# A change to a kernel

A Trainium2 kernel in Tile for eight cores. Each change is traced through the code before it is run; then its result is given, and at the end why.

## The inputs

From the reference program:

~~~python
kernel_name = 'mk_conv_seq_d4_conv_nchw16_498f11'
~~~

The reference program's inputs, by name, type and shape, before any split over the cores:

~~~text
x: bfloat16 [4, 16, 512, 512]
L0_conv_pos_w: bfloat16 [16, 1, 3, 3]
L0_conv_pos_b: bfloat16 [16]
L0_conv_alpha1: bfloat16 [1, 1, 16]
L0_conv_beta1: bfloat16 [1, 1, 16]
L0_conv_color1: bfloat16 [16, 16]
L0_conv_qkv_w: bfloat16 [48, 16]
L0_conv_qkv_b: bfloat16 [48]
L0_conv_proj_w: bfloat16 [16, 16]
L0_conv_proj_b: bfloat16 [16]
L0_conv_alpha2: bfloat16 [1, 1, 16]
L0_conv_beta2: bfloat16 [1, 1, 16]
L0_conv_color2: bfloat16 [16, 16]
L0_conv_fc1_w: bfloat16 [64, 16]
L0_conv_fc1_b: bfloat16 [64]
L0_conv_fc2_w: bfloat16 [16, 64]
L0_conv_fc2_b: bfloat16 [16]
L1_conv_weight: bfloat16 [16, 16, 3, 3]
L1_conv_gamma: bfloat16 [16]
L1_conv_beta: bfloat16 [16]
L2_conv_w1: bfloat16 [16, 16, 3, 3]
L2_conv_b1: bfloat16 [16]
L2_conv_w2: bfloat16 [16, 16, 3, 3]
L2_conv_b2: bfloat16 [16]
L3_conv_conv_w: bfloat16 [16, 16, 3, 3]
L3_conv_w1: bfloat16 [128, 16]
L3_conv_b1: bfloat16 [128]
L3_conv_w2: bfloat16 [16, 128]
L3_conv_b2: bfloat16 [16]
~~~

## The kernel

This version passes the check below. Parts that the changes do not touch are left out, as marked.

~~~python
import numpy as np
import concourse.bass as bass
import concourse.replica_groups as rg
from concourse import mybir
from concourse.libnrt import PhysicalAddress
F = mybir.ActivationFunctionType
A = mybir.AluOpType
bf = mybir.dt.bfloat16
f32 = mybir.dt.float32
# ... lines 10 to 16 stand in the diff
def const_tables():
    p = np.arange(128)
    j, c = p // 16, p % 16
    q = np.arange(128)
    jq, cq = q // 16, q % 16
    cols = {}
    cols["I"] = (p[:, None] == q[None]) * 1.0
    cols["MJ"] = (j[:, None] == jq[None]) * 1.0
    for h in range(2):
        cols[f"MV{h}"] = (j[:, None] == jq[None]) * (cq[None] // 8 == h)
    cols["AVG"] = (c[:, None] == cq[None]) / 64.0
    cols["MP"] = (j[:, None] % 2 == np.arange(2)[None]) * 1.0
    cols["HP"] = (p[:, None] // 64 == np.arange(2)[None]) * 1.0
    cols["KM"] = np.stack([(j % 2 == pp) * (c // 8 == h) for pp in range(2) for h in range(2)], 1)
    e = np.zeros((128, 48))
# ... lines 32 to 34 left out
    cols["E48"] = e
    cols["R16"] = (p[:, None] == cq[None]) * 1.0
    cols["R64"] = (p[:, None] == (q % 64)[None]) * 1.0
    cols["ONE"] = np.ones((128, 128))
    dr = p[:, None] // 16 - q[None] // 16
# ... lines 40 to 45 stand in the diff
    off, arrs, o = {}, [], 0
    for k, v in cols.items():
        off[k] = (o, v.shape[1])
        o += v.shape[1]
        arrs.append(np.asarray(v, np.float32))
    flags = np.zeros((8, 128, 4), np.float32)
    for r in range(8):
        half = r % 2
        tb = (p // 16) % 2
        flags[r, :, 0] = np.where(tb == 0, half, 1)
        flags[r, :, 1] = np.where(tb == 1, 1 - half, 1)
# ... lines 57 to 60 left out
def kernel(tc, ins, outs):
    nc = tc.nc
    V, S, T, G = nc.vector, nc.scalar, nc.tensor, nc.gpsimd
    out = outs[0]
    pid = nc.partition_id()
    half = pid % 2
# ... lines 67 to 70 left out
    ins = {k: v[:] for k, v in ins.items()}
    out = out[:]
    x = ins["x"]
    def dram(ap):
        return ap
# ... lines 76 to 81 stand in the diff
        nc.gpsimd.dma_start(out=FL[:], in_=flagd[:][bass.ds(pid, 1)].rearrange("o p f -> (o p) f"))
        Cb = cp.tile([128, tab.shape[1]], bf, name="Cb")
        def cst(k, dt=bf, rows=128):
            o, n = off[k]
            return (Cb if dt == bf else C32)[0:rows, o:o + n]
        lhT = cp.tile([128, 4, 3, 128], bf, name="lhT")
        lhH = cp.tile([96, 4, 128], bf, name="lhH")
        lqT = cp.tile([128, 3, 128], f16, name="lqT")
        lqH = cp.tile([96, 128], f16, name="lqH")
        wq = cp.tile([128, 128], bf, name="wq")
        wk = cp.tile([128, 128], bf, name="wk")
        wv = cp.tile([128, 2, 128], bf, name="wv")
# ... lines 94 to 104 left out
        KM = cst("KM", f32)
        E48 = cst("E48")
        def conv(pst, LT, LH, X, w, H, hw):
            for dx in range(3):
                T.matmul(pst, LT[:, dx, :], X[:, w, dx:dx + 512], start=dx == 0, stop=False)
            T.matmul(pst, LH, H[:, hw, :], start=False, stop=True)
        def halo(eng, H, X, w0, n, ring):
            def put(h0, o, r0, p0, m, dx):
                while m > 0:
                    k = min(m, ring - r0 % ring)
                    eng.dma_start(out=H[h0:h0 + 16, o:o + k, :], in_=X[p0:p0 + 16, r0 % ring:r0 % ring + k, dx:dx + 512])
                    o, r0, m = o + k, r0 + k, m - k
            for dx in range(3):
                a = max(w0, 1)
                if a < w0 + n:
                    put(32 * dx, a - w0, a - 1, 112, w0 + n - a, dx)
                b = min(w0 + n, 32)
                if b > w0:
# ... lines 123 to 141 stand in the diff
                return psM.tile([128, 512], f32, name="pm")
            Vt = [sc.tile([128, 8, 4, 48], bf, name=f"Vt{i}") for i in range(3)]
            for t in Vt:
# ... lines 145 to 155 stand in the diff
                G.memset(H[:, 0:n, 0:1], 0.0)
                G.memset(H[:, 0:n, 511:512], 0.0)
                def rows(r0, m):
                    return bass.ds(half * 248 + r0, m, step=8) if m > 1 else bass.ds(half * 248 + r0, 1)
                for r in range(8):
                    nc.sync.dma_start(out=X[16 * r:16 * r + 16, 0:n, 1:513], in_=x[0, :, rows(8 * w0 + r, n), :])
                for tb in range(2):
                    for dx in range(3):
                        h0 = 32 * dx + 16 * tb
                        dlo, dhi = max(0, 1 - dx), min(512, 513 - dx)
                        cs = slice(dlo + dx - 1, dhi + dx - 1)
                        wa = 0
                        if tb == 0 and k == 0:
                            nc.sync.dma_start(out=H[h0:h0 + 16, 0:1, dlo:dhi], in_=x[0, :, bass.ds(half * 247, 1), cs])
                            wa = 1
                        if tb == 1 and k == 4:
                            nc.sync.dma_start(out=H[h0:h0 + 16, 0:1, dlo:dhi], in_=x[0, :, bass.ds(half * 247 + 264, 1), cs])
# ... lines 173 to 178 stand in the diff
            def convw(k, w):
                X, H = XS[k]
                pm = pmt()
                conv(pm[:], lhT[:, 0], lhH[:, 0], X, w, H, w)
                V.scalar_tensor_tensor(x1As[k][:, w, :], pm[:], wr10[:, 9:10], X[:, w, 1:513], A.add, A.add)
            def to_b(k):
                a_move(k, x1d[k], x1As[k], True)
                fw = 512 if k < 4 else 64
                x1B = sp.tile([128, 4096], bf, name="x1B")
                b_move(k, x1d[k], x1B[:, 0:8 * fw], False)
                x1Bs[k] = x1B[:, 0:8 * fw].rearrange("p (r x) -> p r x", r=8)
            def reorder(k, hf):
# ... lines 191 to 198 left out
            def grp(b, i, k, hf, gi):
                o = Grp()
                o.b, o.i, o.k, o.hf, o.gi = b, i, k, hf, gi
                o.P = {}
                return o
            def xg(o):
                return x1ws[o.k, o.hf][:, 8 * o.gi:8 * o.gi + 8, :]
            def kmm(o):
                pm = pmt()
                T.matmul(pm[:], wk[:], xg(o).rearrange("p w m -> p (w m)"), start=True, stop=True)
                o.ks = sp.tile([128, 512], bf, name="ks")
                V.tensor_copy(o.ks[:], pm[:])
            def qmm(o):
                pm = pmt()
# ... lines 213 to 225 stand in the diff
                    o.vt = Vt[vcount[0] % 3]
                    vcount[0] += 1
                pm = pmt()
                for wi in range(4):
                    for h in range(2):
                        T.matmul(pm[64 * h:64 * h + 64, 128 * wi:128 * wi + 128], xg(o)[:, 4 * wb + wi, :], wv[:, h, :], start=True, stop=True)
                V.tensor_copy(o.vt[:, 4 * wb:4 * wb + 4, :, :].rearrange("p w t (z c) -> p w t z c", c=16)[:, :, :, 0:3:2, :],
                              pm[:].rearrange("p (w t z c) -> p w t z c", w=4, t=4, z=2))
# ... lines 234 to 245 left out
            def dd(o):
                o.pd = psO.tile([128, 512], f32, name="pd")
                for q in range(2):
                    for t in range(4):
                        T.matmul(o.pd[32 * t:32 * t + 32, :], E48[:, 16 * q:16 * q + 32], o.P[2 * (t // 2) + q][:, t % 2, :], start=q == 0, stop=q == 1)
            def pv(o):
                o.po = psO.tile([128, 512], f32, name="po")
                for w in range(8):
                    for q in range(2):
                        for t in range(4):
                            T.matmul(o.po[32 * t:32 * t + 32, 64 * w:64 * w + 64], o.vt[:, w, t, 16 * q:16 * q + 32],
                                     o.P[2 * (t // 2) + q][:, t % 2, 64 * w:64 * w + 64], start=q == 0, stop=q == 1)
            def lnr(o):
                o.l = sp.tile([128, 512], f32, name="ld_")
                S.activation(o.l[:], o.pd[:], F.Ln)
# ... lines 261 to 268 stand in the diff
            def proj(o):
                pm = pmt()
                T.matmul(pm[:], wp[:], o.o[:], start=True, stop=True)
                V.scalar_tensor_tensor(x2s[o.b][:, o.i, :], pm[:], bcol(1), xg(o).rearrange("p w m -> p (w m)"), A.add, A.add)
            def fc1(o):
                x2g = x2s[o.b][:, o.i, :]
                o.h1 = sp.tile([128, 4, 512], bf, name="h1")
                for tp in range(2):
                    un = psS.tile([128, 2, 512], f32, name="un")
                    for ti in range(2):
                        t = 2 * tp + ti
                        T.matmul(un[:, ti, :], wf1[32 * t:32 * t + 32].rearrange("p a b -> p (a b)"), x2g[32 * t:32 * t + 32, :], start=True, stop=True)
                    S.activation(o.h1[:, 2 * tp:2 * tp + 2, :], un[:], F.Gelu, bias=b1f[:, 0:1])
            def fc2(o):
                pf = psO.tile([128, 512], f32, name="po" if o.i % 2 else "pd")
                for t in range(4):
                    T.matmul(pf[32 * t:32 * t + 32, :], wf2[:].rearrange("p a b -> p (a b)"), o.h1[:, t, :], start=True, stop=True)
                vw = sp.tile([128, 512], bf, name="vw")
                V.scalar_tensor_tensor(vw[:], pf[:], bcol(2), x2s[o.b][:, o.i, :], A.add, A.add)
                V.tensor_reduce(mxs[:, o.n:o.n + 1], vw[:], AX, A.max, apply_absolute_value=True)
                k = o.k
                fw = 512 if k < 4 else 64
                if k not in vBs:
                    vBs[k] = sp.tile([128, 4096], bf, name="vB")
# ... lines 293 to 309 stand in the diff
                    o.P[u] = sp.tile([128, 2, 512], bf, name="Pt", bufs=6)
                for t in range(4):
                    un = psS.tile([128, 2, 512], f32, name="un")
                    for q in range(2):
                        for w in range(8):
                            T.matmul(un[64 * (w % 2):64 * (w % 2) + 64, q, 128 * (w // 2):128 * (w // 2) + 128], o.qs[32 * t:32 * t + 32, 64 * w:64 * w + 64],
                                     o.kz[32 * t:32 * t + 32, q, w].rearrange("p h m -> p (h m)"), start=True, stop=True)
                    u3 = un[:].rearrange("p q (a m) -> p (q a) m", m=64)
                    mx = sc.tile([128, 3, 16], f32, name="mx")
                    V.tensor_reduce(mx[:, 0, :], u3, AX, A.max)
                    e = sp.tile([128, 16, 64], f32, name="e", tag="h1")
                    V.tensor_tensor(e[:], u3, mx[:, 0, :].unsqueeze(2).to_broadcast([128, 16, 64]), A.subtract)
                    S.activation(e[:], e[:], F.Exp)
                    V.tensor_reduce(mx[:, 1, :], e[:], AX, A.add)
                    V.reciprocal(mx[:, 2, :], mx[:, 1, :])
                    pn = sp.tile([128, 2, 512], bf, name="Pt", bufs=6)
                    V.tensor_tensor(pn[:].rearrange("p q (a m) -> p (q a) m", m=64), e[:], mx[:, 2, :].unsqueeze(2).to_broadcast([128, 16, 64]), A.mult)
                    for q in range(2):
                        pm = pmt()
                        for wq in range(4):
# ... lines 330 to 338 stand in the diff
                                fw = 512 if o.k < 4 else 64
                                x1B = sp.tile([128, 4096], bf, name="x1B")
                                b_move(o.k, x1d[o.k], x1B[:, 0:8 * fw], False)
                                x1Bs[o.k] = x1B[:, 0:8 * fw].rearrange("p (r x) -> p r x", r=8)
                            reorder(o.k, o.hf)
                        qk(o)
                        vv(o, 0)
                        vv(o, 1)
                        safe(o)
                        pv(o)
# ... lines 349 to 356 stand in the diff
            flat = [o for bt in groups for o in bt]
            for i, o in enumerate(flat):
                o.n = i
            nsb = tc.no_sync_barrier
            wp_cm = tc.sbuf_pool(name="wprep", bufs=1)
            wp_ = wp_cm.__enter__()
            loads(0)
            def ld(name, shape, src, eng=nc.scalar):
                t = wp_.tile(shape, bf, name=name)
                eng.dma_start(out=t[:], in_=src[:])
                return t
# ... lines 368 to 375 stand in the diff
            for i, k in enumerate(CW):
                n = 9 if i == 0 else 144
                nc.scalar.dma_start(out=Wn[:, i, 0:n], in_=ins[k].rearrange("o i a b -> o (i a b)"))
# ... lines 379 to 425 left out
            def transpose(src, n, m, nm):
                p = ps([m, n])
                T.matmul(p, src[:], cst("I", bf, n)[:, 0:n], start=True, stop=True)
                tb = wp_.tile([m, n], bf, name=nm + "b")
# ... lines 430 to 506 left out
            def late_weights():
                wf = wp_.tile([16, 144], f32, name="wf")
                V.tensor_copy(wf[:], Wn[:, 4, :])
                wm = wp_.tile([16, 1], f32, name="wm")
# ... lines 511 to 548 left out
            def late_weights2():
                for cv in range(1, 5):
                    p = ps([128, 512])
                    for dx in range(3):
                        T.matmul(p[:, dx * 128:dx * 128 + 128], TT[:, cv, dx, :], cst("I"), start=True, stop=True)
                    T.matmul(p[0:96, 384:512], TH[:, cv, :], cst("I"), start=True, stop=True)
                    dT, dH = (lhT[:, cv], lhH[:, cv]) if cv < 4 else (lqT[:], lqH[:])
# ... lines 556 to 559 left out
                convw(1, w)
            to_b(1)
            loads(2)
# ... lines 563 to 569 stand in the diff
            def steps(o, prev, pp, nxt, nx2):
                scores(o, 0)
                nsb()
                while deferred:
                    deferred.pop(0)()
                    nsb()
# ... lines 576 to 581 stand in the diff
                    pv(prev)
                    nsb()
                if nxt:
                    vv(nxt, 0)
# ... lines 586 to 600 left out
                if pp:
                    proj(pp)
# ... lines 603 to 607 left out
            for b in range(4):
                x2s[b] = sp.tile([128, 9, 512], bf, name="x2c", bufs=1)
                G_ = groups[b]
                nsb()
                S.preload_act_table_set("natural_log_exp_and_others")
# ... lines 613 to 619 stand in the diff
                        reorder(b + 1, 0)
                    if i == 5 and b == 3:
                        reorder(4, 0)
                    steps(o, at(i - 1), at(i - 2), at(i + 1), at(i + 2))
                cv = b + 2
                ncv = CH[cv][1] if cv < 5 else 0
                z, y = G_[-1], G_[-2]
# ... lines 627 to 630 left out
                norm(y)
                nsb()
                pv(z)
# ... lines 634 to 655 stand in the diff
                        nsb()
                    if last:
                        fc2(last)
# ... lines 659 to 666 stand in the diff
                    last = o
                deferred.append(lambda o=last: fc2(o))
                if ncv >= L:
                    deferred.append(lambda cv=cv, w=ncv - 1: convw(cv, w))
                if ncv:
# ... lines 672 to 674 left out
                            loads(cv + 1)
                    deferred.append(fin)
                if b == 3:
# ... lines 678 to 731 stand in the diff
            sel = sl.tile([128, 2], f32, name="sel")
            V.tensor_scalar(sel[:], ag[:, 0, :], FL[:, 2:3], None, A.mult)
            V.scalar_tensor_tensor(sel[:], ag[:, 1, :], FL[:, 3:4], sel[:], A.mult, A.add)
            me = cp.tile([128, 2], f32, name="me")
            V.tensor_tensor(me[:, 0:1], sel[:, 0:1], Kc[:], A.add)
            V.scalar_tensor_tensor(me[:, 1:2], me[:, 0:1], me[:, 0:1], sel[:, 1:2], A.mult, A.add)
            meall = cp.tile([128, 8, 2], f32, name="meall")
            with tc.collective(replica_groups=GROUP, shared_outs=[meall[:]], sems=1) as cc:
                (recv,) = cc.sems
                cc.remote_dma_broadcast_einops(meall[:], me[:], remote_sem=recv, repeat="R p f -> S p R f")
                cc.wait_inc(recv, 16, acquire=[meall[:]])
            sm = sl.tile([128, 2], f32, name="sm")
            V.tensor_reduce(sm[:], meall[:].rearrange("p r f -> p f r"), AX, A.add)
            p = pl.tile([128, 512], f32, name="p")
            T.matmul(p[:, 0:2], cst("AVG", f32), sm[:], start=True, stop=True)
            g = sl.tile([128, 8], f32, name="g")
            V.tensor_copy(g[:, 0:2], p[:, 0:2])
            V.scalar_tensor_tensor(g[:, 2:3], g[:, 0:1], g[:, 0:1], g[:, 1:2], A.mult, A.subtract)
            V.scalar_tensor_tensor(g[:, 3:4], alpha[:], 1.0 / 127.0, wstep[:], A.mult, A.mult)
            V.scalar_tensor_tensor(g[:, 4:5], g[:, 3:4], g[:, 3:4], g[:, 2:3], A.mult, A.mult)
            V.tensor_scalar(g[:, 4:5], g[:, 4:5], -1.0, 0.0, A.mult, A.max)
            V.tensor_scalar(g[:, 4:5], g[:, 4:5], 1e-5, None, A.add)
            S.activation(g[:, 5:6], g[:, 4:5], F.Sqrt)
            V.reciprocal(g[:, 6:7], g[:, 5:6])
# ... lines 756 to 775 stand in the diff
                if w0 == 0:
# ... lines 777 to 793 stand in the diff
                p = pc.tile([128, 512], f32, name="pcv")
                conv(p[:], lhT[:, 2], lhH[:, 2], hm, w % RW, Hh, w - h0)
                V.scalar_tensor_tensor(x2[:, w % RW, 1:513], p[:], bcol(6), xL[:, w, 1:513], A.add, A.add)
            Y, PO, HH = {}, {}, {}
            def c3(w):
                Hh, h0 = HT[3, w]
                p = pc.tile([128, 512], f32, name="pcv")
                conv(p[:], lhT[:, 3], lhH[:, 3], x2, w % RW, Hh, w - h0)
                Y[w] = s2.tile([128, 512], bf, name="y3")
                S.copy(Y[w][:], p[:])
            def w1(w, q):
                uns = [pu.tile([128, 2, 512], f32, name="un2") for _ in range(2)]
                for t in range(4):
                    T.matmul(uns[t // 2][:, t % 2, :], w31[32 * t:32 * t + 32, q, :], Y[w][32 * t:32 * t + 32, :], start=True, stop=True)
                for tp in range(2):
                    h = s2.tile([128, 2, 512], bf, name="h3", bufs=6)
                    if tp == 0:
                        S.activation(h[:], uns[tp][:], F.Relu, bias=b31[:, 0:1])
                    else:
                        V.tensor_scalar(h[:], uns[tp][:], b31[:, 0:1], 0.0, A.add, A.max)
                    HH[w, q, tp] = h
            def w2(w):
                PO[w] = pw.tile([128, 512], f32, name="po2")
                for qq in range(2):
# ... lines 818 to 879 stand in the diff
                nsb()
# ... lines 881 to 894 stand in the diff
                        if wx >= 4 and wx % 4 == 0:
                            prep(st, X, wx - 4)
# ... lines 897 to 905 stand in the diff
~~~

## The check

Each version is built for the chip and then run in the instruction-level simulator with its race detector on. The run must end, and the outputs must be finite and agree with the reference within bounds. A version can fail by a data race, a semaphore race, a deadlock, NaN or inf, wrong values, a read of memory that it has not written, or a refusal by the build. The simulator fills memory that was never written with NaN and refuses most reads of bytes that still belong to an earlier tile. Tile gives a tile its slot at its first write; tiles of one tag take their slots in the order in which the code first writes them, while other ready work may be reordered; a deadlock over slots is found when the kernel is built.

## Change 1, to the kernel above

~~~diff
--- before.py
+++ after.py
@@ -10,7 +10,7 @@
 f16 = mybir.dt.float16
 AX = mybir.AxisListType.X
 GROUP = [list(range(8))]
-GUARD = 6000.0
+GUARD = 1850.0
 CH = [(0, 8), (8, 8), (16, 8), (24, 8), (32, 1)]
 def input_shard_spec():
     return {"x": (("core_a", "core_b"), None, None, None)}
@@ -40,6 +40,7 @@
     big = {}
     for dy in range(3):
         big[f"M{dy}"] = (dr == dy - 1) * (c[:, None] == cq[None])
+    cols["TB"] = np.stack([(p // 16) % 2 == 0, (p // 16) % 2 == 1], 1)
     hx, ht = p // 32, (p // 16) % 2
     big["HM"] = (c[:, None] == cq[None]) * np.where(ht[:, None] == 0, q[None] // 16 == 0, q[None] // 16 == 7) * (p[:, None] < 96)
     cols["SEL"] = (np.arange(9)[None] == (2 * ht * 3 + hx)[:, None]) * (p[:, None] < 96)
@@ -76,6 +77,13 @@
     with tc.sbuf_pool(name="const", bufs=1) as cp, tc.tile_pool(name="dr", bufs=1, space=bass.MemoryType.DRAM) as dp:
         x1d = [dp.tile([8, 16, 8, 512], bf, name=f"x1d{i}") for i in range(4)] + [dp.tile([8, 16, 8, 64], bf, name="x1d4")]
         vd = [dp.tile([8, 16, 8, 512], bf, name=f"vd{i}") for i in range(4)] + [dp.tile([8, 16, 8, 64], bf, name="vd4")]
+        mall = cp.tile([128, 8, 1], f32, name="mall")
+        alpha = cp.tile([128, 1], f32, name="alpha")
+        inv = cp.tile([128, 1], f32, name="inv")
+        scl = cp.tile([128, 2], f32, name="scl")
+        m1 = cp.tile([128, 1], f32, name="m1")
+        m2 = cp.tile([1, 1], f32, name="m2")
+        m3 = cp.tile([128, 1], f32, name="m3")
         C32 = cp.tile([128, tab.shape[1]], f32, name="C32")
         nc.scalar.dma_start(out=C32[:], in_=tabd[:])
         FL = cp.tile([128, 4], f32, name="FL")
@@ -123,19 +131,23 @@
                     put(32 * dx + 16, 0, w0 + 1, 0, b - w0, dx)
         def mv(d, s_, store):
             nc.sync.dma_start(out=d if store else s_, in_=s_ if store else d)
-        def a_move(k, d, t, store):
+        def a_move(k, d, t, store, x0=0, x1=512):
             for r in range(8):
                 if k < 4:
-                    mv(d[:, :, r, :].rearrange("w c x -> c w x"), t[16 * r:16 * r + 16, :, :], store)
+                    mv(d[:, :, r, x0:x1].rearrange("w c x -> c w x"), t[16 * r:16 * r + 16, :, x0:x1], store)
                 else:
                     mv(d[:, :, r, :].rearrange("j c x -> c j x"), t[16 * r:16 * r + 16, 0, :].rearrange("c (j x) -> c j x", j=8), store)
         def b_move(k, d, t, store):
             mv(d[:].rearrange("j c r x -> (j c) (r x)"), t, store)
-        vp_cm = tc.sbuf_pool(name="vp", bufs=1)
+        vp_cm = tc.sbuf_pool(name="vp", bufs=1, side="right")
         vp = vp_cm.__enter__()
-        vAll = vp.tile([128, 33, 512], bf, name="vAll")
-        vA = [vAll[:, w0:w0 + n, :] for w0, n in CH]
+        vAll = vp.tile([128, 33, 514], bf, name="vAll")
+        vA = [vAll[:, w0:w0 + n, 1:513] for w0, n in CH]
         mxs = vp.tile([128, 33], f32, name="mxs")
+        xh_cm = tc.sbuf_pool(name="xh", bufs=2, side="right")
+        xh = xh_cm.__enter__()
+        vh_cm = tc.sbuf_pool(name="vh", bufs=1, side="right")
+        vhs = []
         with tc.sbuf_pool(name="p1", bufs=2) as sp, tc.sbuf_pool(name="p1c", bufs=1) as sc, \
                 tc.psum_pool(name="psS", bufs=2) as psS, tc.psum_pool(name="psO", bufs=1) as psO, tc.psum_pool(name="psM", bufs=2) as psM:
             def pmt():
@@ -145,11 +157,11 @@
                 G.memset(t[:], 0.0)
             XS, x1As, x1Bs, x1ws, vBs, x2s = {}, {}, {}, {}, {}, {}
             acc = sc.tile([128, 512], f32, name="acc")
-            G.memset(acc[:], 0.0)
+            gm = sc.tile([128, 8], f32, name="gm")
             def loads(k):
                 w0, n = CH[k]
-                X = sp.tile([128, 8, 514], bf, name="X")
-                H = sp.tile([96, 8, 512], bf, name="H")
+                X = xh.tile([128, 8, 514], bf, name="X")
+                H = xh.tile([96, 8, 512], bf, name="H")
                 XS[k] = (X, H)
                 G.memset(X[:, 0:n, 0:1], 0.0)
                 G.memset(X[:, 0:n, 513:514], 0.0)
@@ -173,6 +185,20 @@
                             continue
                         nc.sync.dma_start(out=H[h0:h0 + 16, wa:n, dlo:dhi], in_=x[0, :, rows(8 * (w0 + wa) + (-1 if tb == 0 else 8), n - wa), cs])
                 x1As[k] = sp.tile([128, 8, 512], bf, name="x1A", bufs=1)
+            def vhalo(k):
+                vH = vhs[0]
+                eng = nc.gpsimd if k == 3 else nc.sync
+                w0 = CH[k][0]
+                for dx in range(3):
+                    dlo, dhi = max(0, 1 - dx), min(512, 513 - dx)
+                    cs = slice(dlo + dx - 1, dhi + dx - 1)
+                    top, bot = vH[32 * dx:32 * dx + 16], vH[32 * dx + 16:32 * dx + 32]
+                    if k == 4:
+                        eng.dma_start(out=bot[:, 31, dlo:dhi], in_=vA[4][0:16, 0, cs])
+                        continue
+                    eng.dma_start(out=top[:, w0 + 1:w0 + 9, dlo:dhi], in_=vd[k][:, :, 7, cs].rearrange("w c x -> c w x"))
+                    j0 = 1 if k == 0 else 0
+                    eng.dma_start(out=bot[:, w0 - 1 + j0:w0 + 7, dlo:dhi], in_=vd[k][j0:8, :, 0, cs].rearrange("w c x -> c w x"))
             def flagfix(k):
                 H = XS[k][1]
                 V.tensor_scalar(H[:, 0, :], H[:, 0, :], FL[0:96, k // 4:k // 4 + 1], None, A.mult)
@@ -213,13 +239,15 @@
                 T.matmul(pm[:], wq[:], xg(o).rearrange("p w m -> p (w m)"), start=True, stop=True)
                 o.qs = sp.tile([128, 512], bf, name="qs", bufs=3)
                 V.tensor_scalar(o.qs[:], pm[:], bcol(8), None, A.add)
+            def kzz(o):
                 o.kz = sp.tile([128, 2, 8, 2, 64], bf, name="kz", bufs=3)
                 for q in range(2):
                     for h in range(2):
-                        (G if q and h else V).tensor_scalar(o.kz[:, q, :, h, :], o.ks[:].rearrange("p (w m) -> p w m", w=8), KM[:, 2 * q + h:2 * q + h + 1], None, A.mult)
+                        V.tensor_scalar(o.kz[:, q, :, h, :], o.ks[:].rearrange("p (w m) -> p w m", w=8), KM[:, 2 * q + h:2 * q + h + 1], None, A.mult)
             def qk(o):
                 kmm(o)
                 qmm(o)
+                kzz(o)
             vcount = [0]
             def vv(o, wb):
                 if wb == 0:
@@ -261,8 +289,11 @@
             def rexp(o):
                 o.R = sp.tile([128, 512], f32, name="R")
                 S.activation(o.R[:], o.l[:], F.Exp, scale=-1.0)
-                G.tensor_tensor(o.l[:], o.l[:], o.l[:], A.mult)
-                G.tensor_tensor(acc[:], acc[:], o.l[:], A.add)
+                if o.i == 0:
+                    G.tensor_tensor(acc[:], o.l[:], o.l[:], A.mult)
+                else:
+                    G.tensor_tensor(o.l[:], o.l[:], o.l[:], A.mult)
+                    G.tensor_tensor(acc[:], acc[:], o.l[:], A.add)
             def norm(o):
                 o.o = sp.tile([128, 512], bf, name="o")
                 V.tensor_tensor(o.o[:], o.po[:], o.R[:], A.mult)
@@ -293,17 +324,24 @@
                 vBf = vBs[k][:, 0:8 * fw].rearrange("p (r x) -> p r x", r=8)
                 c0 = 256 * o.hf + 64 * o.gi
                 G.tensor_copy(vBf[:, :, c0:c0 + 64].rearrange("p r (w x) -> p w r x", x=8), vw[:].rearrange("p (w r x) -> p w r x", w=8, r=8))
-                if c0 + 64 == fw:
+                if k == 3 and o.gi == 3:
+                    x0 = 256 * o.hf
+                    mv(vd[k][:, :, :, x0:x0 + 256].rearrange("j c r x -> (j c) r x"), vBf[:, :, x0:x0 + 256], True)
+                    a_move(k, vd[k], vA[k], False, x0, x0 + 256)
+                    if o.hf:
+                        vhalo(k)
+                elif c0 + 64 == fw:
                     b_move(k, vd[k], vBs[k][:, 0:8 * fw], True)
                     a_move(k, vd[k], vA[k], False)
+                    if vhs:
+                        vhalo(k)
             def guard():
-                gm = sc.tile([128, 2], f32, name="gm")
-                V.tensor_reduce(gm[:, 0:1], acc[:], AX, A.max)
+                V.tensor_reduce(gm[:, 5:6], gm[:, 0:4], AX, A.max)
                 pm = pmt()
-                T.matmul(pm[0:1, 0:128], gm[:, 0:1], cst("I", f32), start=True, stop=True)
-                V.tensor_reduce(gm[0:1, 1:2], pm[0:1, 0:128], AX, A.max)
+                T.matmul(pm[0:1, 0:128], gm[:, 5:6], cst("I", f32), start=True, stop=True)
+                V.tensor_reduce(gm[0:1, 6:7], pm[0:1, 0:128], AX, A.max)
                 okf = sc.tile([1, 1], mybir.dt.int32, name="okf")
-                V.tensor_scalar(okf[:], gm[0:1, 1:2], GUARD, None, A.is_le)
+                V.tensor_scalar(okf[:], gm[0:1, 6:7], GUARD, None, A.is_le)
                 return okf
             def safe(o):
                 for u in range(4):
@@ -330,9 +368,10 @@
                             T.matmul(pm[:, 128 * wq:128 * wq + 128], pn[:, q, 128 * wq:128 * wq + 128], cst("I"), start=True, stop=True)
                         V.tensor_copy(o.P[2 * (t // 2) + q][:, t % 2, :], pm[:])
             def fallback():
+                keep = dict(vBs)
                 vBs.clear()
                 for b, bt in enumerate(groups):
-                    x2s[b] = sp.tile([128, 9, 512], bf, name="x2c", bufs=1)
+                    x2s[b] = x2s[3]
                     for o in bt:
                         if o.gi == 0:
                             if o.hf == 0:
@@ -349,8 +388,11 @@
                         o.o = sp.tile([128, 512], bf, name="o")
                         V.tensor_copy(o.o[:], o.po[:])
                         proj(o)
-                        fc1(o)
-                        fc2(o)
+                        if b < 3:
+                            fc1(o)
+                            fc2(o)
+                vBs.clear()
+                vBs.update(keep)
             batches = [[(k, hf, gi) for hf in range(2) for gi in range(4)] for k in range(4)]
             batches[3].append((4, 0, 0))
             groups = [[grp(b, i, *t) for i, t in enumerate(bt)] for b, bt in enumerate(batches)]
@@ -368,8 +410,8 @@
             def ps(shape, name="pp"):
                 return pmt()[0:shape[0], 0:shape[1]]
             CW = ["L0_conv_pos_w", "L2_conv_w1", "L2_conv_w2", "L3_conv_conv_w", "L1_conv_weight"]
-            v3 = vA[3].rearrange("p w x -> p (w x)")
-            C2 = vA[2].rearrange("p w x -> p (w x)")[:, 0:512]
+            v3 = vAll[:, 24:32, :].rearrange("p w x -> p (w x)")
+            C2 = vAll[:, 16, 0:512]
             nc.scalar.dma_start(out=C2, in_=tab2d[:])
             Wn = v3[0:16, 3200:3920].rearrange("p (v c) -> p v c", v=5)
             nc.scalar.dma_start(out=Wn[:, 0, 9:10], in_=ins["L0_conv_pos_b"].rearrange("(c o) -> c o", o=1))
@@ -563,7 +605,8 @@
             nsb()
             reorder(0, 0)
             qk(flat[0])
-            qk(flat[1])
+            kmm(flat[1])
+            qmm(flat[1])
             vv(flat[0], 0)
             vv(flat[0], 1)
             deferred = []
@@ -576,6 +619,9 @@
                 if pp:
                     norm(pp)
                     nsb()
+                if nxt:
+                    kzz(nxt)
+                    nsb()
                 if prev:
                     dd(prev)
                     nsb()
@@ -613,7 +659,17 @@
                 nsb()
                 L = len(G_)
                 at = lambda i: G_[i] if 0 <= i < L else None
+                if b == 3:
+                    xh_cm.__exit__(None, None, None)
+                    vH = vh_cm.__enter__().tile([96, 33, 512], bf, name="vH")
+                    vhs.append(vH)
+                    G.memset(vH[:, :, 0:1], 0.0)
+                    G.memset(vH[:, :, 511:512], 0.0)
+                    G.memset(vH[:, 0, :], 0.0)
+                    G.memset(vH[:, 32, :], 0.0)
                 for i, o in enumerate(G_):
+                    if b == 3 and i in (2, 3):
+                        vhalo(i - 2)
                     if i == 1:
                         reorder(b, 1)
                     if i == 5 and b < 3:
@@ -634,22 +690,33 @@
                 nsb()
                 proj(y)
                 nsb()
+                V.tensor_reduce(gm[:, b:b + 1], acc[:], AX, A.max)
                 if b == 3:
                     okf = guard()
+                    norm(z)
+                    nsb()
+                    proj(z)
+                    nsb()
+                    wp_cm.__exit__(None, None, None)
+                    okv = nc.values_load(okf[0:1, 0:1], min_val=0, max_val=1)
+                    with tc.If(okv == 0):
+                        fallback()
                     nsb()
                 if b == 0:
                     late_weights2()
+                    G.memset(vAll[:, :, 0:1], 0.0)
+                    G.memset(vAll[:, :, 513:514], 0.0)
                     nsb()
                 last = None
-                for i, o in enumerate(G_):
+                for i, o in enumerate(G_ if b < 3 else G_[-1:] + G_[:-1]):
                     fc1(o)
                     nsb()
-                    if i == 0:
+                    if i == 0 and b < 3:
                         norm(z)
                         nsb()
                         proj(z)
                         nsb()
-                    elif i <= ncv:
+                    elif 0 < i <= ncv:
                         if cv == 4:
                             flagfix(4)
                         convw(cv, i - 1)
@@ -659,8 +726,10 @@
                         nsb()
                     if b < 3 and i >= L - 2:
                         nf = groups[b + 1][i - L + 2]
-                        qk(nf)
+                        kmm(nf)
+                        qmm(nf)
                         if nf.i == 0:
+                            kzz(nf)
                             vv(nf, 0)
                             vv(nf, 1)
                         nsb()
@@ -678,54 +747,43 @@
                     while deferred:
                         deferred.pop(0)()
                 nsb()
-            wp_cm.__exit__(None, None, None)
-            okv = nc.values_load(okf[0:1, 0:1], min_val=0, max_val=1)
-            with tc.If(okv == 0):
-                fallback()
-        mall = cp.tile([128, 8, 1], f32, name="mall")
-        alpha = cp.tile([128, 1], f32, name="alpha")
-        inv = cp.tile([128, 1], f32, name="inv")
-        with tc.sbuf_pool(name="b1", bufs=1) as sb, tc.psum_pool(name="b1p", bufs=1) as pb:
-            m1 = sb.tile([128, 1], f32, name="m1")
             V.tensor_reduce(m1[:], mxs[:], AX, A.max)
-            p = pb.tile([1, 128], f32, name="p")
-            T.matmul(p[:], m1[:], cst("I", f32), start=True, stop=True)
-            m2 = sb.tile([1, 1], f32, name="m2")
-            V.tensor_reduce(m2[:], p[:], AX, A.max)
-            p2 = pb.tile([128, 1], f32, name="p2")
-            T.matmul(p2[:], cst("ONE", f32, 1), m2[:], start=True, stop=True)
-            m3 = cp.tile([128, 1], f32, name="m3")
-            V.tensor_copy(m3[:], p2[:])
-            with tc.collective(replica_groups=GROUP, shared_outs=[mall[:]], sems=1) as cc:
-                (recv,) = cc.sems
-                cc.remote_dma_broadcast_einops(mall[:], m3[:], remote_sem=recv, repeat="R p f -> S p R f")
-                cc.wait_inc(recv, 16, acquire=[mall[:]])
-            V.tensor_reduce(alpha[:], mall[:].rearrange("p r f -> p (r f)"), AX, A.max)
-            V.reciprocal(inv[:], alpha[:])
-            V.tensor_scalar(inv[:], inv[:], 127.0, None, A.mult)
-        xp_cm = tc.sbuf_pool(name="xp", bufs=1, side="right") if False else tc.sbuf_pool(name="xp", bufs=1)
-        xp = xp_cm.__enter__()
-        xL = xp.tile([128, 33, 514], bf, name="xL")
-        G.memset(xL[:, :, 0:1], 0.0)
-        G.memset(xL[:, :, 513:514], 0.0)
-        scl = xp.tile([128, 2], f32, name="scl")
-        with tc.sbuf_pool(name="l1", bufs=1) as sl, tc.psum_pool(name="l1p", bufs=4) as pl:
-            q16 = sl.tile([128, 33, 514], f16, name="q16")
-            HQ = sl.tile([96, 33, 512], f16, name="HQ")
-            G.memset(q16[:, :, 0:1], 1536.0)
-            G.memset(q16[:, :, 513:514], 1536.0)
-            G.memset(HQ[:, 0, :], 1536.0)
-            G.memset(HQ[:, 32, :], 1536.0)
+            p = pmt()
+            T.matmul(p[0:1, 0:128], m1[:], cst("I", f32), start=True, stop=True)
+            V.tensor_reduce(m2[:], p[0:1, 0:128], AX, A.max)
+            p = pmt()
+            T.matmul(p[:, 0:1], cst("ONE", f32, 1), m2[:], start=True, stop=True)
+            V.tensor_copy(m3[:], p[:, 0:1])
+        with tc.collective(replica_groups=GROUP, shared_outs=[mall[:]], sems=1) as cc:
+            (recv,) = cc.sems
+            cc.remote_dma_broadcast_einops(mall[:], m3[:], remote_sem=recv, repeat="R p f -> S p R f")
+            cc.wait_inc(recv, 16, acquire=[mall[:]])
+        V.tensor_reduce(alpha[:], mall[:].rearrange("p r f -> p (r f)"), AX, A.max)
+        V.reciprocal(inv[:], alpha[:])
+        V.tensor_scalar(inv[:], inv[:], 127.0, None, A.mult)
+        xL = vAll
+        q16, HQ = vAll[:].bitcast(f16), vH[:].bitcast(f16)
+        with tc.sbuf_pool(name="l1", bufs=1) as sl, tc.psum_pool(name="l1p", bufs=6) as pl:
             st = sl.tile([128, 33, 6], f32, name="st")
-            for k, (w0, n) in enumerate(CH):
-                V.tensor_scalar(q16[:, w0:w0 + n, 1:513], vA[k], inv[:, 0:1], 1536.0, A.mult, A.add)
-            for (w0, n) in CH:
-                halo(nc.sync, HQ[:, w0:w0 + n], q16, w0, n, 64)
+            CL = [(0, 2), (2, 6), (8, 8), (16, 8), (24, 9)]
+            def quant(w0, n):
+                V.tensor_scalar(q16[:, w0:w0 + n, :], vAll[:, w0:w0 + n, :], inv[:, 0:1], 1536.0, A.mult, A.add)
+                V.tensor_scalar(HQ[:, w0:w0 + n, :], vH[:, w0:w0 + n, :], inv[0:96, 0:1], 1536.0, A.mult, A.add)
+            quant(*CL[0])
+            for i, (w0, n) in enumerate(CL):
+                if i + 1 < len(CL):
+                    quant(*CL[i + 1])
+                nsb()
                 for w in range(w0, w0 + n):
                     p = pl.tile([128, 512], f32, name="p")
                     conv(p[:], lqT, lqH[:], q16, w, HQ, w)
                     V.bn_stats(st[:, w, :], p[:])
                     S.activation(xL[:, w, 1:513], p[:], F.Identity, bias=Kc[:, 0:1])
+                    if w in (8, 16, 24):
+                        halo(nc.sync, vH[:, w - 8:w], xL, w - 8, 8, 64)
+                G.memset(xL[:, w0:w0 + n, 0:1], 0.0)
+                G.memset(xL[:, w0:w0 + n, 513:514], 0.0)
+            halo(nc.sync, vH[:, 24:33], xL, 24, 9, 64)
             ag = sl.tile([128, 2, 2], f32, name="ag")
             V.bn_aggr(ag[:, 0, :], st[:, 0:32, :])
             V.bn_aggr(ag[:, 1, :], st[:, 1:33, :])
@@ -756,20 +814,19 @@
             V.scalar_tensor_tensor(scl[:, 0:1], g[:, 6:7], g[:, 3:4], bcol(3), A.mult, A.mult)
             V.scalar_tensor_tensor(g[:, 7:8], g[:, 0:1], -1.0, scl[:, 0:1], A.mult, A.mult)
             V.tensor_tensor(scl[:, 1:2], g[:, 7:8], bcol(4), A.add)
-        PIECES = [(0, 4), (4, 4), (8, 4), (12, 4), (16, 4), (20, 4), (24, 4), (28, 2), (30, 2)]
-        od = nc.dram_tensor("od", [16, 264, 512], bf)
+        PIECES = [(2 * i, 2) for i in range(15)] + [(30, 1), (31, 1)]
         with tc.sbuf_pool(name="p2", bufs=1) as s1, tc.sbuf_pool(name="p2r", bufs=2) as s2, \
                 tc.psum_pool(name="pc", bufs=2) as pc, tc.psum_pool(name="pu", bufs=2) as pu, tc.psum_pool(name="pw", bufs=2) as pw:
             RW = 16
             hm = s1.tile([128, RW, 514], bf, name="hm")
             x2 = s1.tile([128, RW, 514], bf, name="x2")
             OR = s1.tile([128, 12, 512], bf, name="OR")
-            slots = [vAll[0:112].rearrange("p w x -> p (w x)")[:, 0:16384], s1.tile([112, 16384], bf, name="slot1")[:]]
+            slots = [s1.tile([128, 7, 1024], bf, name=f"slot{i}") for i in range(2)]
             for t in (hm, x2):
                 G.memset(t[:, :, 0:1], 0.0)
                 G.memset(t[:, :, 513:514], 0.0)
-            Hs = {i: [s1.tile([96, 4, 512], bf, name=f"H{i}{j}") for j in range(2)] for i in range(1, 4)}
-            hcnt = {1: 0, 2: 0, 3: 0}
+            Hs = {i: [s1.tile([96, 4, 512], bf, name=f"H{i}{j}") for j in range(2)] for i in range(2, 4)}
+            hcnt = {2: 0, 3: 0}
             def gethalo(i, X, w0, n):
                 Hh = Hs[i][hcnt[i] % 2]
                 hcnt[i] += 1
@@ -777,17 +834,22 @@
                     G.memset(Hh[:, 0, :], 0.0)
                 if w0 + n == 33:
                     V.memset(Hh[:, n - 1, :], 0.0)
-                halo(nc.sync, Hh, X, w0, n, 64 if i == 1 else RW)
+                halo(nc.sync, Hh, X, w0, n, RW)
                 return Hh
             def stage0(w0, n):
-                a = xL[:, w0:w0 + n, 1:513]
-                V.tensor_scalar(a, a, scl[:, 0:1], scl[:, 1:2], A.mult, A.add)
-                V.tensor_scalar(a, a, 0.0, 6.0, A.max, A.min)
+                b = vH[:, w0:w0 + n, :]
+                for a, m in ((xL[:, w0:w0 + n, 1:513], 128), (b, 96)):
+                    V.tensor_scalar(a, a, scl[0:m, 0:1], scl[0:m, 1:2], A.mult, A.add)
+                    V.tensor_scalar(a, a, 0.0, 6.0, A.max, A.min)
+                V.memset(b[0:32, :, 0:1], 0.0)
+                V.memset(b[64:96, :, 511:512], 0.0)
+                for wz, tb in ((0, 1), (32, 0)):
+                    if w0 <= wz < w0 + n:
+                        V.tensor_scalar(vH[:, wz, :], vH[:, wz, :], cst("TB", f32, 96)[:, tb:tb + 1], None, A.mult)
             HT = {}
             def c1(w):
-                Hh, h0 = HT[1, w]
                 p = pc.tile([128, 512], f32, name="pcv")
-                conv(p[:], lhT[:, 1], lhH[:, 1], xL, w, Hh, w - h0)
+                conv(p[:], lhT[:, 1], lhH[:, 1], xL, w, vH, w)
                 S.activation(hm[:, w % RW, 1:513], p[:], F.Relu, bias=bcol(5))
             def c2(w):
                 Hh, h0 = HT[2, w]
@@ -818,62 +880,52 @@
                     for t in range(4):
                         T.matmul(PO[w][32 * t:32 * t + 32, :], w32[:, 16 - 16 * qq:48 - 16 * qq], HH[w, qq, t // 2][:, t % 2, :], start=qq == 0, stop=qq == 1)
                 V.scalar_tensor_tensor(OR[:, w % 12, :], PO[w][:], bcol(7), x2[:, w % RW, 1:513], A.add, A.add)
-            def rowdma(dst, w0, n):
-                o = 0
-                while n > 0:
-                    m = min(n, 12 - w0 % 12)
-                    for r in range(8):
-                        rs = bass.ds(8 * o + r, m, step=8) if m > 1 else bass.ds(8 * o + r, 1)
-                        G.dma_start(out=dst[:, rs, :], in_=OR[16 * r:16 * r + 16, w0 % 12:w0 % 12 + m, :])
-                    w0 += m
-                    o += m
-                    n -= m
+            def orow(eng, r, w, src):
+                y = 256 * (r % 2) + 8 * w
+                eng.dma_start(out=out[r // 2, :, y:y + 8, :].rearrange("c r x -> r c x"), in_=src)
             def send(c):
                 a0, m = PIECES[c]
-                slot = slots[c % 2][:, 0:m * 4096]
+                slot = slots[c % 2][:]
+                for w in range(a0, a0 + m):
+                    orow(nc.sync, 0, w, OR[:, w % 12, :])
                 with tc.collective(replica_groups=GROUP, shared_outs=[slot], sems=1, alternate_barrier_sems=True) as cc:
                     for arm in tc.SwitchCoreId([mybir.EngineType.Pool], n=128):
                         rank = arm.logical % 8
                         root = PhysicalAddress.from_phys(rg.logical_to_physical_core_id(arm.logical - rank, 0))
                         if rank:
                             mk = rg.get_dma_mask_from_physical(arm.pa.phys, root.phys)
-                            a = rank % 2 + a0
-                            rows = od[:, 8 * a:8 * (a + m), :]
-                            rowdma(rows, a, m)
-                            cc.remote_dma(slot[16 * rank - 16:16 * rank, :], rows.rearrange("c y x -> c (y x)"), remote_sem=cc.sems[0],
-                                          pid=root.pnc, routing_id=root.rid, dma_engine_mask=mk)
+                            for i in range(m):
+                                cc.remote_dma(slot[:, rank - 1, 512 * i:512 * i + 512], OR[:, (a0 + i + rank % 2) % 12, :], remote_sem=cc.sems[0],
+                                              pid=root.pnc, routing_id=root.rid, dma_engine_mask=mk)
                         else:
                             tot = 0
-                            rowdma(out[0, :, 8 * a0:8 * (a0 + m), :], a0, m)
                             cc.wait_entry_barrier(synchronizes=[slot])
                             for r in range(1, 8):
                                 s = PhysicalAddress.from_phys(rg.logical_to_physical_core_id(arm.logical + r, 0))
-                                tot += bin(rg.get_dma_mask_from_physical(s.phys, arm.pa.phys)).count("1")
+                                tot += m * bin(rg.get_dma_mask_from_physical(s.phys, arm.pa.phys)).count("1")
                             cc.wait_inc(cc.sems[0], tot, acquire=[slot])
-                            for r in range(1, 8):
-                                dst = out[r // 2, :, 256 * (r % 2) + 8 * a0:256 * (r % 2) + 8 * (a0 + m), :]
-                                G.dma_start(out=dst.rearrange("c y x -> c (y x)"), in_=slot[16 * r - 16:16 * r, :])
-            D2, D3 = 7, 14
+                            for i in range(m):
+                                for r in range(1, 8):
+                                    orow(G, r, a0 + i, slot[:, r - 1, 512 * i:512 * i + 512])
+            D2, D3 = 8, 16
             def prep(st, X, w):
                 n = min(4, 33 - w)
                 Hh = gethalo(st, X, w, n)
                 for i in range(n):
                     HT[st, w + i] = (Hh, w)
-            stage0(0, 8)
-            prep(1, xL, 0)
-            stage0(8, 4)
+            S0 = [(0, 2), (2, 2), (4, 4), (8, 4)] + [(w, 4) for w in range(12, 28, 4)] + [(28, 5)]
             sent = 0
-            outd = 0
+            n0 = 0
             ok = lambda w: 0 <= w < 33
             for t in range(33 + D3 + 3):
                 wa, wb, wc, wm, wo = t, t - D2, t - D3, t - D3 - 1, t - D3 - 2
                 nsb()
+                while n0 < len(S0) and S0[n0][0] <= t + (2 if t < 4 else 5):
+                    stage0(*S0[n0])
+                    n0 += 1
+                nsb()
                 if ok(wa):
                     c1(wa)
-                    if wa % 4 == 0 and wa + 12 < 33:
-                        stage0(wa + 12, min(4, 33 - wa - 12))
-                    if wa % 4 == 0 and wa + 4 < 33:
-                        prep(1, xL, wa + 4)
                 nsb()
                 if ok(wm):
                     w1(wm, 0)
@@ -881,14 +933,14 @@
                 if ok(wb):
                     c2(wb)
                 nsb()
+                if ok(wc):
+                    c3(wc)
+                nsb()
+                if ok(wm):
+                    w1(wm, 1)
+                nsb()
                 if ok(wo):
                     w2(wo)
-                nsb()
-                if ok(wc):
-                    c3(wc)
-                nsb()
-                if ok(wm):
-                    w1(wm, 1)
                 nsb()
                 for st, wx, X in ((2, wa, hm), (3, wb, x2)):
                     if ok(wx):
@@ -897,9 +949,8 @@
                         if wx == 32:
                             prep(st, X, 32)
                 if ok(wo):
-                    outd = wo + 1
-                    while sent < len(PIECES) and outd >= sum(PIECES[sent]) + 1:
+                    while sent < len(PIECES) and wo + 1 >= sum(PIECES[sent]) + 1:
                         send(sent)
                         sent += 1
-        xp_cm.__exit__(None, None, None)
+            vh_cm.__exit__(None, None, None)
         vp_cm.__exit__(None, None, None)
~~~

### Trace

1. The hunks in order.
- GUARD becomes 1850; a `TB` mask joins the tables; `mall`, `alpha`, `inv`, `scl`, `m1`–`m3` move to `cp`.
- `a_move` takes a column range. `vAll` is 514 wide, pool `vp` goes to the right side, and X and H move to pool `xh`.
- `vhalo` fills `vH` [96,33,512] from `vd` and, for k = 4, from `vA[4]`. `kzz` is split from `qmm`. `acc` restarts per batch, with maxima in `gm[:, b]`.
- Chunk 3 is stored by halves. The fallback moves before the last fc1 loop. `xh` closes and `vH` opens at b == 3.
- The maximum uses `pmt()`. Quantisation runs in place in `vAll` and `vH`, and the halo is copied back into `vH`.
- Pieces shrink to 2 or 1 windows; `send` reads `OR` directly; slots are [128,7,1024].
- `D2, D3` become 8 and 16. The main loop puts `c3` and `w1(wm, 1)` before `w2(wo)`.

2. `TB` and the pools. `TB` enters `cols` before the offset loop, so `cst("TB", f32, 96)` reads written C32 columns. One X/H pair is 8224 + 8192 bytes, so two make 32832. `vH` takes 33792 on the same side after `xh` closes, 960 bytes more, and `vAll` grows by 132. Is X read after the close? Chunk 4's only window is `convw(4, 0)` at b == 2, i == 1, before b == 3. That closes it.

3. Is every byte of `vH` written? Tops: `w0 + 1:w0 + 9` gives 1..8, 9..16, 17..24 and 25..32, with row 0 memset. Bottoms: k = 0 gives 0..6, k = 1 gives 7..14, k = 2 gives 15..22, k = 3 gives 23..30, k = 4 gives 31, with row 32 memset. Columns 0 and 511 are memset first and overwritten where data exists. `vhalo(0)` and `vhalo(1)` run at i = 2 and 3. Chunk 2's last fc2 is deferred into step 0 of b == 3, when `vhs` is already set. All 33 rows are covered.

4. The last batch. `G_[-1:] + G_[:-1]` puts k = 4 first, and in its fc2 `vA[4]` arrives by `a_move` before `vhalo(4)` reads it. Group (3,1,3) is last and calls `vhalo(3)` after both halves are stored. The fallback writes `x2s[3]` for b = 0..2, then all nine entries for b = 3, and the ordinary fc1 loop follows. `keep` restores `vBs`. This holds.

5. `kzz` order. `flat[1]` gets `kmm` and `qmm`, and its `kz` comes in step 0 as `nxt`. At a batch change only `nf.i == 0` gets `kzz` at once; index 1 is again `nxt` of the next step. The lines dealing with `nx2` are left out.

6. `gm` and `acc`: `o.i == 0` overwrites `acc`, and columns 0..3 are written before `guard` reads `gm[:, 0:4]`. Nothing is read unwritten.

7. In-place quantisation. Zero borders become 1536. `conv` reads only row w of `q16` and `HQ`, then the activation writes row w. At w = 8 the halo rewrites `vH` rows 0..7, whose convs are issued, and reads `xL` rows 0..8, all written. Could row 8's stale border reach a result? It lands in column 0 or 511, which `stage0` zeroes by `b[0:32, :, 0:1]` and `b[64:96, :, 511:512]`. Row 0's top half keeps fp16 1536, bits 0x6600, which is finite as bf16, is clamped to 6 and is multiplied by `TB` zero. This closes.

8. Delays. `prep` at wx overwrites the buffer of windows wx-12..wx-9; c2 has reached wx-8 by then. At wx = 32 there are two preps; the second writes only row 0 of the buffer holding 24..27, and `c2(24)` stands earlier in that trip. The same spacing of 8 serves stage 3. `hm[w % 16]` is rewritten at t = w + 16, and c2 read it at w + 8. `x2` is rewritten at w + 24 after `w2` at w + 18.

9. `send`. Piece (0,2) goes at wo = 2, when `OR` rows 0..2 exist. The increment total scales with m as the number of remote copies does. For m = 1 only 512 columns are written and read. `OR` is reused 12 windows later; whether the local read is tracked rests on the builder. No fault follows from the printed lines.

10. The reordered loop against `h = s2.tile([128, 2, 512], bf, name="h3", bufs=6)`. Each `w1` call creates two h3 tiles, so a window needs four. The old order was `w1(wm, 0)`, `c2`, `w2(wo)`, `c3`, `w1(wm, 1)`. With wo = wm - 1, four tiles of wo plus two of wm make exactly six before `w2(wo)` frees four.

11. The new order at wm = 1, wo = 0 (t = 18). Window 0 made tiles 1..4 at t = 17. `w1(1, 0)` makes 5 and 6, filling all six slots. `w1(1, 1)` then needs tiles 7 and 8. Their slots are held by `HH[0, 0, 0]` and `HH[0, 0, 1]`, whose only reader is `w2(0)`, which now stands after `w1(1, 1)` and an `nsb()`.

12. Can `w2(0)` run first? Its inputs are ready, and its PE work does not need tile 7. If `nsb` ordered only each engine's own queue, its matmuls could follow those of `w1(1, 1)` while the Relu waits. If it orders the schedule across engines, the Relu must be placed before those matmuls, while its slot is released only by them: a cycle at build. `nsb` is `tc.no_sync_barrier`, placed between every phase, and the old sequence fits the six slots exactly.

13. Weighing. The `vH` coverage, the in-place halo and the ring delays close by counts. The one count that fails is h3: eight tiles live across a scheduling barrier against six slots, from the second window on. The likely first failure is a slot deadlock at build, moderated by the doubt over how wide the barrier reaches.

Verdict before the run: it deadlocks (chance of passing: 42 in 100).

### Result

The version deadlocked.

~~~text
concourse.bass_interp.DeadlockException: Deadlock detected!
Tile h3_18361 (needed by I-18362, InstActivation from kernel.py::873) is waiting for a slot of tag 'h3' (without tag= or offset=, a tile's tag is its name) of pool 'p2r' (bufs=6); all of that tag's slots are held by h3_18288, h3_18290, h3_18314, h3_18316, h3_18335, h3_18337.
If the tiles on a line above must be live at the same time, raise bufs= for their tag or give some of them another tag.
Core 0, ins I-18364, InstTensorScalarPtr from kernel.py::875 deadlocked waiting for instruction I-18362, InstActivation from kernel.py::873 to start in instruction I-18364
Core 0, ins I-18365, InstTileBarrier from kernel.py::941 deadlocked waiting for instruction I-18362, InstActivation from kernel.py::873 to start in instruction I-18365
Core 0, ins I-18365, InstTileBarrier from kernel.py::941 deadlocked waiting for instruction I-18364, InstTensorScalarPtr from kernel.py::875 to start in instruction I-18365
Core 0, ins I-18367, InstMatmult from kernel.py::881 deadlocked waiting for instruction I-18365, InstTileBarrier from kernel.py::941 to start in instruction I-18367
Core 0, ins I-18368, InstMatmult from kernel.py::881 deadlocked waiting for instruction I-18365, InstTileBarrier from kernel.py::941 to start in instruction I-18368
Core 0, ins I-18368, InstMatmult from kernel.py::881 deadlocked waiting for instruction I-18367, InstMatmult from kernel.py::881 to start in instruction I-18368
Core 0, ins I-18369, InstMatmult from kernel.py::881 deadlocked waiting for instruction I-18367, InstMatmult from kernel.py::881 to start in instruction I-18369
Core 0, ins I-18370, InstMatmult from kernel.py::881 deadlo
~~~

## Why change 1 failed

Another version passed the same check. Against the failing version:

~~~diff
--- before.py
+++ after.py
@@ -868,7 +868,7 @@
                 for t in range(4):
                     T.matmul(uns[t // 2][:, t % 2, :], w31[32 * t:32 * t + 32, q, :], Y[w][32 * t:32 * t + 32, :], start=True, stop=True)
                 for tp in range(2):
-                    h = s2.tile([128, 2, 512], bf, name="h3", bufs=6)
+                    h = s2.tile([128, 2, 512], bf, name="h3", bufs=8)
                     if tp == 0:
                         S.activation(h[:], uns[tp][:], F.Relu, bias=b31[:, 0:1])
                     else:
@@ -883,6 +883,11 @@
             def orow(eng, r, w, src):
                 y = 256 * (r % 2) + 8 * w
                 eng.dma_start(out=out[r // 2, :, y:y + 8, :].rearrange("c r x -> r c x"), in_=src)
+            def flush(c):
+                a0, m = PIECES[c]
+                for i in range(m):
+                    for r in range(1, 8):
+                        orow(G, r, a0 + i, slots[c % 2][:, r - 1, 512 * i:512 * i + 512])
             def send(c):
                 a0, m = PIECES[c]
                 slot = slots[c % 2][:]
@@ -903,10 +908,11 @@
                             for r in range(1, 8):
                                 s = PhysicalAddress.from_phys(rg.logical_to_physical_core_id(arm.logical + r, 0))
                                 tot += m * bin(rg.get_dma_mask_from_physical(s.phys, arm.pa.phys)).count("1")
+                            if c:
+                                flush(c - 1)
                             cc.wait_inc(cc.sems[0], tot, acquire=[slot])
-                            for i in range(m):
-                                for r in range(1, 8):
-                                    orow(G, r, a0 + i, slot[:, r - 1, 512 * i:512 * i + 512])
+                            if c == len(PIECES) - 1:
+                                flush(c)
             D2, D3 = 8, 16
             def prep(st, X, w):
                 n = min(4, 33 - w)
~~~

The hunk `@@ -881,14 +933,14 @@` in the main loop moves `c3` and `w1(wm, 1)` ahead of `w2(wo)`, while `h = s2.tile([128, 2, 512], bf, name="h3", bufs=6)` keeps six slots. With wm = t - 17 and wo = t - 18, trip t = 17 makes four h3 tiles for window 0, and trip t = 18 makes two more in `w1(1, 0)`. Those are the six holders in the message, h3_18288 to h3_18337.

`w1(1, 1)` then needs a seventh, h3_18361, for its Relu I-18362. The oldest tiles are freed only after `w2(0)` reads them. Its matmuls, I-18367 onward, stand behind the `nsb()` barrier I-18365, which waits for I-18362 and I-18364. The Relu waits for a slot, the barrier for the Relu, and the matmuls for the barrier.

The rule comes from the message: a tile waits for a free slot of its tag, and here the barrier keeps the freeing reader behind the waiting writer. In the old kernel the same `bufs=6` was protected by order: `w2(wo)` ran after `w1(wm, 0)`, so exactly six tiles were live before four were released.

`bufs=8` is the cure, not a silencing: four tiles of wo and four of wm fit, and `w2(wo)` then frees four. The other two hunks of that diff move the root's output copies into `flush`; they touch neither an h3 tile nor the order of `w1` and `w2`.

On a chip. The build stops while the instructions are being ordered, so no program exists and nothing reaches a chip.

The trace in hindsight. Steps 10 and 11 decided it; their 4 + 2 = 6 slots and t = 18 recount, and the six holders in the message agree. Step 12 left open how far `nsb` reaches. The message settles it: the TensorE matmuls of `w2` wait for an InstTileBarrier that waits for the ScalarE Relu and the InstTensorScalarPtr.

One phrase outran the print: step 7, "is clamped to 6". The sign of `bcol(3)`, and so of `scl`, is not printed. A negative scale gives 0; either value is then multiplied by the zero of `TB`, so the step's close stands. Step 1 is wrong in a detail: `mall`, `alpha`, `inv` and `m3` were `cp` tiles already and are only declared earlier, while `m1`, `m2` and `scl` are the ones that change pool. Nothing later rests on it.

Step 5 rests on left-out lines for `nx2`, and step 9 left the tracking of `OR` to the builder. The deadlock settles neither; the passing version reached its end with that same `OR` read.

To carry over. When a loop is reordered so that a producer moves ahead of the reader that releases its tag's tiles, with a `no_sync_barrier` between them, recount the tiles live at that point across both iterations against `bufs`.
